# Re-timing of the attention, routing and MLP steps in the static schedule, with an added wait in the input loader

A Trainium2 kernel in raw Bass, reviewed for correctness before it was run.

## The reference

~~~python
import numpy as np
import jax
import jax.numpy as jnp
def _softmax(x, axis=-1):
    return jax.nn.softmax(x, axis=axis)
def _gelu(x):
    return jax.nn.gelu(x, approximate=True)
def _silu(x):
    return jax.nn.silu(x)
def _sigmoid(x):
    return jax.nn.sigmoid(x)
def _layernorm(x, axis=-1, eps=1e-05):
    m = jnp.mean(x, axis=axis, keepdims=True)
    v = jnp.var(x, axis=axis, keepdims=True)
    return (x - m) / jnp.sqrt(v + eps)
def _scatter_add(tgt, idx, src, axis=0):
    return tgt.at[idx].add(src)
def _segment_sum(src, seg, n):
    return jax.ops.segment_sum(src, seg, n)
kernel_name = 'mk_xattn_ffn_d1_seqx_r4_939086'
def setup_inputs(seed: int=0):
    np.random.seed(seed)
    _w = jnp.asarray
    def _rec_inputs():
        import jax
        import jax.numpy as jnp
        _rk = jax.random.key(seed)
        x = -0.0002928 + 1 * jax.random.normal(jax.random.fold_in(_rk, 1), (16, 128, 256), jnp.float32)
        _lenS = 128 - jax.random.randint(jax.random.fold_in(_rk, 7), (16,), 0, max(1, 128 // 4) + 1, jnp.int32)
        _lenS2 = 128 - jax.random.randint(jax.random.fold_in(_rk, 8), (16,), 0, max(1, 128 // 4) + 1, jnp.int32)
        _ctx_1024P = jax.random.normal(jax.random.fold_in(_rk, 11), (16, 16, 256), jnp.float32)
        _ctx_1024c = jax.random.dirichlet(jax.random.fold_in(_rk, 511), 0.3 * jnp.ones((16,), jnp.float32), (16, 128))
        _ctx_1024t = jnp.einsum('bsk,bkd->bsd', _ctx_1024c, _ctx_1024P)
        _ctx_1024t = _ctx_1024t * jax.lax.rsqrt(jnp.mean(jnp.square(_ctx_1024t)) + 1e-12) * 0.953939
        ctx_1024 = -1.39393e-06 + 0.999914 * (_ctx_1024t + 0.3 * jax.random.normal(jax.random.fold_in(_rk, 611), (16, 128, 256), jnp.float32))
        return (x, ctx_1024)
    x, ctx_1024 = _rec_inputs()
    def _L0_xattn_setup():
        import jax, jax.numpy as jnp
        import numpy as np
        D_MODEL = 256
        N_HEAD = 16
        D_HEAD = D_MODEL // N_HEAD
        key = jax.random.key(seed)
        ks = jax.random.split(key, 6)
        B, L, M = (2, 512, 512)
        q = jax.random.normal(ks[0], (B, L, D_MODEL), dtype=jnp.float32)
        kv = jax.random.normal(ks[1], (B, L, D_MODEL), dtype=jnp.float32)
        mem = jax.random.normal(ks[2], (B, M, D_MODEL), dtype=jnp.float32)
        s = 1.0 / np.sqrt(D_MODEL)
        w_q = jax.random.normal(ks[3], (D_MODEL, D_MODEL), dtype=jnp.float32) * s
        w_kv = jax.random.normal(ks[4], (D_MODEL, 2 * D_HEAD), dtype=jnp.float32) * s
        w_concat = jax.random.normal(ks[5], (D_MODEL, D_MODEL), dtype=jnp.float32) * s
        return {'q': q, 'kv': kv, 'mem': mem, 'w_q': w_q, 'w_kv': w_kv, 'w_concat': w_concat}
    _L0_xattn_all = _L0_xattn_setup()
    _L0_xattn_in = {k: v for k, v in _L0_xattn_all.items() if k in ('w_q', 'w_kv', 'w_concat')}
    del _L0_xattn_all
    def _L0_ffn_setup():
        import math
        import jax, jax.numpy as jnp
        import numpy as np
        HIDDEN = 256
        INTER = 1024
        EXPERTS = 8
        B, T = (4, 512)
        EPS = 1e-12
        CAP_FACTOR = 1.0
        MIN_CAP = 4
        def layer_norm(x, g, b, eps=EPS):
            m = jnp.mean(x, axis=-1, keepdims=True)
            v = jnp.var(x, axis=-1, keepdims=True)
            return (x - m) * jax.lax.rsqrt(v + eps) * g + b
        def top1_gate(x, wg, capacity):
            logits = x @ wg
            gates = jax.nn.softmax(logits, axis=-1)
            E = wg.shape[-1]
            idx = jnp.argmax(gates, axis=-1)
            mask1 = jax.nn.one_hot(idx, E, dtype=gates.dtype)
            locations = jnp.cumsum(mask1, axis=0) - mask1
            mask1 = mask1 * (locations < capacity).astype(gates.dtype)
            gates1_s = jnp.sum(gates * mask1, axis=-1)
            loc_s = jnp.sum(locations * mask1, axis=-1).astype(jnp.int32)
            loc_oh = jax.nn.one_hot(loc_s, capacity, dtype=gates.dtype)
            combine = gates1_s[:, None, None] * mask1[:, :, None] * loc_oh[:, None, :]
            dispatch = jax.lax.stop_gradient((combine > 0).astype(x.dtype))
            return (combine, dispatch)
        key = jax.random.key(seed)
        ks = jax.random.split(key, 8)
        s = 0.02
        return {'x': jax.random.normal(ks[0], (B, T, HIDDEN), jnp.float32), 'attn_nw': jnp.ones((HIDDEN,), jnp.float32), 'attn_nb': jnp.zeros((HIDDEN,), jnp.float32), 'wg': jax.random.normal(ks[1], (HIDDEN, EXPERTS), jnp.float32) * s, 'inter_w': jax.random.normal(ks[2], (EXPERTS, HIDDEN, INTER), jnp.float32) * s, 'inter_b': jnp.zeros((EXPERTS, INTER), jnp.float32), 'output_w': jax.random.normal(ks[3], (EXPERTS, INTER, HIDDEN), jnp.float32) * s, 'output_b': jnp.zeros((EXPERTS, HIDDEN), jnp.float32), 'res_inter_w': jax.random.normal(ks[4], (HIDDEN, INTER), jnp.float32) * s, 'res_inter_b': jnp.zeros((INTER,), jnp.float32), 'res_output_w': jax.random.normal(ks[5], (INTER, HIDDEN), jnp.float32) * s, 'res_output_b': jnp.zeros((HIDDEN,), jnp.float32), 'res_coef': jax.random.normal(ks[6], (HIDDEN, 2), jnp.float32) * s}
    _L0_ffn_all = _L0_ffn_setup()
    _L0_ffn_in = {k: v for k, v in _L0_ffn_all.items() if k in ('attn_nw', 'attn_nb', 'wg', 'inter_w', 'inter_b', 'output_w', 'output_b', 'res_inter_w', 'res_inter_b', 'res_output_w', 'res_output_b', 'res_coef')}
    del _L0_ffn_all
    return {'x': x, 'ctx_1024': ctx_1024, 'L0_xattn_w_q': _L0_xattn_in['w_q'], 'L0_xattn_w_kv': _L0_xattn_in['w_kv'], 'L0_xattn_w_concat': _L0_xattn_in['w_concat'], 'L0_ffn_attn_nw': _L0_ffn_in['attn_nw'], 'L0_ffn_attn_nb': _L0_ffn_in['attn_nb'], 'L0_ffn_wg': _L0_ffn_in['wg'], 'L0_ffn_inter_w': _L0_ffn_in['inter_w'], 'L0_ffn_inter_b': _L0_ffn_in['inter_b'], 'L0_ffn_output_w': _L0_ffn_in['output_w'], 'L0_ffn_output_b': _L0_ffn_in['output_b'], 'L0_ffn_res_inter_w': _L0_ffn_in['res_inter_w'], 'L0_ffn_res_inter_b': _L0_ffn_in['res_inter_b'], 'L0_ffn_res_output_w': _L0_ffn_in['res_output_w'], 'L0_ffn_res_output_b': _L0_ffn_in['res_output_b'], 'L0_ffn_res_coef': _L0_ffn_in['res_coef']}
def reference(x, ctx_1024, L0_xattn_w_q, L0_xattn_w_kv, L0_xattn_w_concat, L0_ffn_attn_nw, L0_ffn_attn_nb, L0_ffn_wg, L0_ffn_inter_w, L0_ffn_inter_b, L0_ffn_output_w, L0_ffn_output_b, L0_ffn_res_inter_w, L0_ffn_res_inter_b, L0_ffn_res_output_w, L0_ffn_res_output_b, L0_ffn_res_coef):
    import jax
    import jax.numpy as jnp
    def _L0_xattn_ref(q, kv, mem, w_q, w_kv, w_concat):
        import jax, jax.numpy as jnp
        import numpy as np
        D_MODEL = 256
        N_HEAD = 16
        D_HEAD = D_MODEL // N_HEAD
        B, L, D = q.shape
        c = jnp.concatenate([mem, kv], axis=1)
        qh = (q @ w_q).reshape(B, L, N_HEAD, D_HEAD).transpose(0, 2, 1, 3)
        kvp = c @ w_kv
        k, v = (kvp[..., :D_HEAD], kvp[..., D_HEAD:])
        attn_score = jnp.einsum('bhid,bjd->bhij', qh, k) / np.sqrt(D_HEAD)
        attn_prob = jax.nn.softmax(attn_score, axis=-1)
        out = jnp.einsum('bhij,bjd->bhid', attn_prob, v)
        out = out.transpose(0, 2, 1, 3).reshape(B, L, D)
        return out @ w_concat
    def _L0_ffn_ref(x, attn_nw, attn_nb, wg, inter_w, inter_b, output_w, output_b, res_inter_w, res_inter_b, res_output_w, res_output_b, res_coef):
        import math
        import jax, jax.numpy as jnp
        import numpy as np
        HIDDEN = 256
        INTER = 1024
        EXPERTS = 8
        B, T = (4, 512)
        EPS = 1e-12
        CAP_FACTOR = 1.0
        MIN_CAP = 4
        def layer_norm(x, g, b, eps=EPS):
            m = jnp.mean(x, axis=-1, keepdims=True)
            v = jnp.var(x, axis=-1, keepdims=True)
            return (x - m) * jax.lax.rsqrt(v + eps) * g + b
        def top1_gate(x, wg, capacity):
            logits = x @ wg
            gates = jax.nn.softmax(logits, axis=-1)
            E = wg.shape[-1]
            idx = jnp.argmax(gates, axis=-1)
            mask1 = jax.nn.one_hot(idx, E, dtype=gates.dtype)
            locations = jnp.cumsum(mask1, axis=0) - mask1
            mask1 = mask1 * (locations < capacity).astype(gates.dtype)
            gates1_s = jnp.sum(gates * mask1, axis=-1)
            loc_s = jnp.sum(locations * mask1, axis=-1).astype(jnp.int32)
            loc_oh = jax.nn.one_hot(loc_s, capacity, dtype=gates.dtype)
            combine = gates1_s[:, None, None] * mask1[:, :, None] * loc_oh[:, None, :]
            dispatch = jax.lax.stop_gradient((combine > 0).astype(x.dtype))
            return (combine, dispatch)
        Bx, Tx, M = x.shape
        S = Bx * Tx
        E = wg.shape[-1]
        capacity = max(MIN_CAP, math.ceil(S / E * CAP_FACTOR))
        residual = x.reshape(S, M)
        attn_out = layer_norm(residual, attn_nw, attn_nb)
        combine, dispatch = top1_gate(attn_out, wg, capacity)
        dispatched = jnp.einsum('sec,sm->ecm', dispatch, attn_out)
        h = jax.nn.gelu(jnp.einsum('ecm,emi->eci', dispatched, inter_w) + inter_b[:, None, :], approximate=True)
        expert_out = jnp.einsum('eci,eim->ecm', h, output_w) + output_b[:, None, :]
        moe_out = jnp.einsum('sec,ecm->sm', combine, expert_out)
        rh = jax.nn.gelu(attn_out @ res_inter_w + res_inter_b, approximate=True)
        res_mlp_out = rh @ res_output_w + res_output_b
        coef = jax.nn.softmax(attn_out @ res_coef, axis=-1)
        out = res_mlp_out * coef[:, :1] + moe_out * coef[:, 1:]
        out = out + residual
        return out.reshape(Bx, Tx, M)
    x = x + _L0_xattn_ref(_layernorm(x, axis=-1), ctx_1024, ctx_1024, L0_xattn_w_q, L0_xattn_w_kv, L0_xattn_w_concat)
    x = x + _L0_ffn_ref(_layernorm(x, axis=-1), L0_ffn_attn_nw, L0_ffn_attn_nb, L0_ffn_wg, L0_ffn_inter_w, L0_ffn_inter_b, L0_ffn_output_w, L0_ffn_output_b, L0_ffn_res_inter_w, L0_ffn_res_inter_b, L0_ffn_res_output_w, L0_ffn_res_output_b, L0_ffn_res_coef)
    return x
_drawn_inputs = setup_inputs
def setup_inputs(seed=0):
    import zlib
    import numpy as np
    out = dict(_drawn_inputs(seed))
    spreads = {'L0_ffn_attn_nw': (1.0, 0.6),
     'L0_ffn_attn_nb': (0.0, 0.8),
     'L0_ffn_inter_b': (0.0, 0.8),
     'L0_ffn_output_b': (0.0, 0.8),
     'L0_ffn_res_inter_b': (0.0, 0.8),
     'L0_ffn_res_output_b': (0.0, 0.96)}
    factors = {'L0_ffn_wg': 8.0,
     'L0_ffn_inter_w': 8.0,
     'L0_ffn_output_w': 8.0,
     'L0_ffn_res_coef': 6.85,
     'L0_ffn_res_inter_w': 2.911}
    for name, (base, spread) in spreads.items():
        noise = np.random.default_rng([zlib.crc32(name.encode()), seed]).standard_normal(out[name].shape)
        drawn = base * np.exp(spread * noise) if base else spread * noise
        out[name] = jnp.asarray(drawn.astype(out[name].dtype))
    for name, factor in factors.items():
        out[name] = (out[name] * factor).astype(out[name].dtype)
    return out
~~~

## The kernel before

This version passed the check below.

Parts that the change does not touch are left out, as marked.

~~~python
import concourse.bass as bass
from concourse import mybir
from contextlib import ExitStack
def xattn_moe_ffn_kernel(nc, x, ctx, w_q, w_kv, w_c, nw, nb, wg, inter_w, inter_b, output_w, output_b,
                         res_inter_w, res_inter_b, res_output_w, res_output_b, res_coef, out):
    f32 = mybir.dt.float32
    bf16 = mybir.dt.bfloat16
    u32 = mybir.dt.uint32
    ALU = mybir.AluOpType
    ACT = mybir.ActivationFunctionType
    AX = mybir.AxisListType.X
    P = 128
    NBATCH, L, D = x.shape
    S = NBATCH * L
    DH = w_kv.shape[1] // 2
    NH = D // DH
    E, _, F = inter_w.shape
    KC = D // P
    FC = F // P
    T = 2
    UT = T * P
    U = S // UT
    CAP = -(-S // E)
    assert CAP == UT and L == P and KC == 2
    N = U + E
    REP = 6
    QPART = (0, 0, 0, 1, 1, 2)
    KPART = (0, 1, 2, 0, 1, 0)
    KS = REP * DH
    NG = E + 2
    G = 4 * T
    HG = NH // 4
    C2 = FC // 2
    NAO = 3
    NPS = 8
    SETS = 4
    SCALE = float(DH) ** -0.5
    ROW = D + 2
    R_RES, R_NW, R_NB = E * FC, E * FC + FC, E * FC + FC + KC
    NVEC = R_NB + KC
    x_v = x.rearrange("(u t) p d -> u p t d", t=T)
    ctx_v = ctx.rearrange("(u t) p d -> u p t d", t=T)
    out_v = out.rearrange("(b p) d -> b p d", p=P)
    dram_q = nc.dram_tensor("dram_q", [2, 3, D, UT], bf16).ap()
    disp = nc.dram_tensor("dispatched", [E * CAP + S, ROW], f32).ap()
    PERIOD = 32.0
    steps = []
    def add(time, *step):
        steps.append((time, len(steps), step))
    add(-200, "small")
    for u in range(U):
        own = PERIOD * u
        front = own - 2 * PERIOD if u != 1 else -30.0 - 24.0
        if u >= 1:
            add(front - PERIOD - 4, "load", u)
        add(front + 10, "ln1", u)
        add(front + 11, "xn", u)
        add(front + 24.1, "ctxT", u)
        add(front + 24.5, "xT", u)
        add(front + 25.0, "kv", u)
        add(front + 26.5, "q", u)
        add(front + 27.0, "vt", u)
        add(front + 27.2, "stack", u)
        for g, phase in enumerate((16.0, 16.1, 18.0, 18.1, 19.5, 21.0, 21.5, 22.0)):
            add(own - PERIOD + phase, "A", u, g)
        add(own - PERIOD + 24.0, "M", u)
        for g in range(G):
            add(own + 1.9 * g, "B", u, g)
            add(own + 1.9 * (g + 2) + 0.3, "PV", u, g)
        for b in range(T):
            add(own + 1.9 * (4 * b + 3 + 2) + 0.4, "o", u, b)
        add(own + 19.6, "oT", u)
        add(own + 20.8, "proj", u)
        add(own + 21.4, "ln2", u)
        add(own + 26.0, "core", u)
        add(own + 28.0, "gate", u)
        add(own + 30.0, "loc", u)
        add(own + PERIOD + 15.0 if u + 1 < U else own + 30.1, "gw", u)
        mlp = own + PERIOD
        for c, phase in enumerate((17.6, 19.0, 20.9, 22.5)):
            add(mlp + phase, "up", u, c)
        mlp += PERIOD
        for t in range(T):
            for q in range(4):
                add(mlp + 1.9 * (4 * t + q) + 0.6, "down", u, t, q)
    add(-180, "wload", -1)
    add(2 * PERIOD, "wload", 0)
    add(3 * PERIOD, "wload", 1)
    add(U * PERIOD + 0.1, "wload", 2)
    add(U * PERIOD + 0.2, "wload", 3)
    for e in range(E):
        own = (U + 1) * PERIOD + 16.0 * (e + 1)
        add((U + 1) * PERIOD + 8.3 if e == 0 else own - 8.0, "ein", e)
        for c, phase in enumerate((0.0, 4.0, 8.0, 12.0)):
            add(own + phase, "up", U + e, c)
        for t in range(T):
            for q in range(4):
                add(own + 16.0 + 1.0 + 8.0 * t + 0.1 * q, "down", U + e, t, q)
        if e + SETS < E:
            add(own + 16.0 + 12.5, "wload", e + SETS)
    add((U + E + 4) * PERIOD, "end")
    plan = [step for _, _, step in sorted(steps)]
    with ExitStack() as ex:
        def sb(name, shape, dt, stack=ex):
            return stack.enter_context(nc.sbuf_tensor(name, shape, dt))
        ident = sb("ident", [P, P], f32)
        tri = sb("tri", [P, P], bf16)
        ones = sb("ones", [P, P], bf16)
        past = sb("past", [P, NBATCH], f32)
        tokid = sb("tokid", [P, NBATCH], f32)
        desc = sb("desc", [P, T, E], f32)
        zrow = sb("zrow", [P, 2 * T, ROW], f32)
        mhalf = sb("mhalf", [P, T, 2], f32)
        vrow = sb("vrow", [NVEC, P], f32)
        vecT = sb("vecT", [P, NVEC], f32)
        resb = sb("resb", [P, D], f32)
        rbias = sb("rbias", [P, D], f32)
        xs = sb("xs", [P, NBATCH, D], f32)
        stats = sb("stats", [P, NBATCH, 6], f32)
        mv1 = sb("mv1", [P, NBATCH, 2], f32)
        va1 = sb("va1", [P, NBATCH], f32)
        rs1 = sb("rs1", [P, NBATCH], f32)
        mv2 = sb("mv2", [P, NBATCH, 2], f32)
        va2 = sb("va2", [P, NBATCH, 2], f32)
        yy = sb("yy", [P, NBATCH, 2], f32)
        oneplus = sb("oneplus", [P, NBATCH], f32)
        mrs = sb("mrs", [P, NBATCH], f32)
        coef0 = sb("coef0", [P, NBATCH], f32)
        slot = sb("slot", [P, NBATCH], u32)
        core = sb("core", [P, 2, T, ROW], f32)
        ao = sb("ao", [P, NAO, KC, UT], f32)
        h = sb("h", [P, 2, FC, UT], f32)
        yrow = sb("yrow", [P, 2, T, D], f32)
        ytmp = sb("ytmp", [P, T, D], f32)
        w1r = sb("w1r", [P, KC, F], f32)
        w2r = sb("w2r", [P, FC, D], f32)
        w1e = [sb(f"w1e{i}", [P, KC, F], f32) for i in range(2)]
        w2e = [sb(f"w2e{i}", [P, FC, D], f32) for i in range(2)]
        wg_raw = sb("wg_raw", [P, KC, NG], f32)
        gmax = sb("gmax", [P, T, 2], f32)
        gd = sb("gd", [P, 2, T, NG], f32)
        ge = sb("ge", [P, T, NG], f32)
        gkey = sb("gkey", [P, T, E], f32)
        gkm = sb("gkm", [P, T], f32)
        onehot = sb("onehot", [P, T, E], bf16)
        running = sb("running", [P, NBATCH + 1, E], bf16)
        gsum = sb("gsum", [P, T, 2], f32)
        grec = sb("grec", [P, T, 2], f32)
        gbase = sb("gbase", [P, T], f32)
        gloc = sb("gloc", [P, T, E], f32)
        gl = sb("gl", [P, T], f32)
        gkeep = sb("gkeep", [P, 2, T], f32)
        gs0 = sb("gs0", [P, T], f32)
        gs1 = sb("gs1", [P, T], f32)
        gw = sb("gw", [P, T], f32)
        att = ex.enter_context(ExitStack())
        ctxs = sb("ctxs", [P, 2, T, D], f32, att)
        xn = sb("xn", [P, T, D], f32, att)
        ctxT = sb("ctxT", [P, KC, UT], f32, att)
        xT = sb("xT", [P, KC, UT], f32, att)
        wq = sb("wq", [P, KC, D], f32, att)
        wkv = sb("wkv", [P, KC, 64], f32, att)
        wc = sb("wc", [P, KC, D], f32, att)
        qres = sb("qres", [P, KC, UT], f32, att)
        qpart = sb("qpart", [P, 3, KC, UT], bf16, att)
        kv32 = sb("kv32", [64, UT], f32, att)
        kres = sb("kres", [DH, UT], f32, att)
        kpart = sb("kpart", [DH, 3, UT], bf16, att)
        v32 = sb("v32", [P, 2, T, DH + 1], f32, att)
        qstack = sb("qstack", [KS + 2, 2, NH, UT], bf16, att)
        kstack = sb("kstack", [KS + 2, 2, UT], bf16, att)
        smax = sb("smax", [P, T * NH], f32, att)
        nmax = sb("nmax", [T * NH, 2, P], bf16, att)
        p32 = sb("p32", [P, NPS, 4, P], f32, att)
        o_rec = sb("o_rec", [P, T, NH], f32, att)
        o_rows = sb("o_rows", [P, T, D], f32, att)
        oT_s = sb("oT", [P, KC, UT], f32, att)
        att.close()
        w1e += [sb(f"w1e{i}", [P, KC, F], f32) for i in range(2, SETS)]
        w2e += [sb(f"w2e{i}", [P, FC, D], f32) for i in range(2, SETS)]
        drow = sb("drow", [P, E, T, ROW], f32)
        rowid = sb("rowid", [P, E, T], u32)
        outb = sb("outb", [P, E, D], f32)
        def weights(n):
            return (w1r, w2r) if n < U else (w1e[(n - U) % SETS], w2e[(n - U) % SETS])
        def two(a):
            return a[:, :].rearrange("p (k t) -> p k t", k=KC)
        mbank = [ex.enter_context(nc.psum_tensor(f"mbank{i}", [P, 512], f32)) for i in range(2)]
        sbank = [ex.enter_context(nc.psum_tensor(f"sbank{i}", [P, 512], f32)) for i in range(2)]
        ubank = [ex.enter_context(nc.psum_tensor(f"ubank{i}", [P, 2, UT], f32)) for i in range(2)]
        pbank = [ex.enter_context(nc.psum_tensor(f"pbank{i}", [P, NH, 32], f32)) for i in range(2)]
        sems = {}
        def sem(name):
            if name not in sems:
                sems[name] = ex.enter_context(nc.semaphore(name))
            return sems[name]
        RING = {"m": mbank, "s": sbank, "u": ubank, "p": pbank}
        FREED = {
            "vec": ("vec_ready", lambda: 1),
            "ctxT": ("ctx_copied", lambda u: u + 1), "xT": ("x_copied", lambda u: u + 1),
            "q": ("q_resid", lambda u: u + 1), "kv": ("kv_copied", lambda u: u + 1),
            "vt": ("v_ready", lambda u: u + 1), "M": ("m_split", lambda u: u + 1),
            "oT": ("oT_copied", lambda u: u + 1), "proj": ("x1_ready", lambda u: u + 1),
            "cT": ("ao_ready", lambda n: n + 1), "lg": ("gate_read", lambda u: u + 1),
            "loc": ("loc_read", lambda u: u + 1), "down": ("down_read", lambda n, t: T * n + t + 1),
            "A": ("a_read", lambda u, g: G * u + g + 1), "B": ("b_exp", lambda u, g: G * u + g + 1),
            "up": ("gelu_done", lambda n, c: 2 * (C2 * n + c + 1)),
            "PV": ("o_ready", lambda u, b: T * u + b + 1),
        }
        def uses(kind, *k):
            if kind == "small":
                return [("m", "vec")]
            if kind in ("ctxT", "xT", "q", "kv", "vt", "M", "oT", "proj", "loc"):
                return [("m", kind) + k]
            if kind == "core":
                return [("m", "cT") + k]
            if kind == "ein":
                return [("m", "cT", U + k[0])]
            if kind == "gate":
                return [("m", "lg") + k]
            if kind == "down":
                return [("m", "down") + k[:2]] if k[2] == 0 else []
            if kind in ("A", "B"):
                return [("s", kind) + k]
            if kind == "up":
                return [("u", "up") + k]
            if kind == "PV":
                return [("p", "PV", k[0], k[1] // HG)] if k[1] % HG == 0 else []
            return []
        place, before_it, held = {}, {}, {ring: [] for ring in RING}
        for step in plan:
            for ring, *key in uses(*step):
                key, line = tuple(key), held[ring]
                place[key] = RING[ring][len(line) % 2]
                before_it[key] = line[-2] if len(line) >= 2 else None
                line.append(key)
        block = ex.enter_context(nc.Block())
        @block.sync
        def _(sp):
            def small():
                sp.dma_start(xs[:, 0:T, :], x_v[0]).then_inc(sem("x_in0"), 16)
                sp.dma_start(ctxs[:, 0, :, :], ctx_v[0]).then_inc(sem("ctx_in0"), 16)
                sp.wait_ge(sem("wkv_zero"), 1)
                for part in range(2):
                    sp.dma_start(wkv[:, :, 32 * part:32 * part + DH],
                                 w_kv[:, part * DH:(part + 1) * DH].rearrange("(k p) n -> p k n", p=P))\
                      .then_inc(sem("wkv_in"), 16)
                sp.dma_start(wq[:, :, :], w_q.rearrange("(k p) n -> p k n", p=P)).then_inc(sem("wq_in"), 16)
                sp.dma_start(xs[:, T:2 * T, :], x_v[1]).then_inc(sem("x_in1"), 16)
                sp.dma_start(ctxs[:, 1, :, :], ctx_v[1]).then_inc(sem("ctx_in1"), 16)
                sp.dma_start(vrow[0:R_RES, :], inter_b.rearrange("e (c p) -> (e c) p", p=P)).then_inc(sem("vec_in"), 16)
                sp.dma_start(vrow[R_RES:R_NW, :], res_inter_b.rearrange("(c p) -> c p", p=P))\
                  .then_inc(sem("vec_in"), 16)
                sp.dma_start(vrow[R_NW:R_NB, :], nw.rearrange("(c p) -> c p", p=P)).then_inc(sem("vec_in"), 16)
                sp.dma_start(vrow[R_NB:NVEC, :], nb.rearrange("(c p) -> c p", p=P)).then_inc(sem("vec_in"), 16)
            def late():
                sp.dma_start(wc[:, :, :], w_c.rearrange("(k p) n -> p k n", p=P)).then_inc(sem("wc_in"), 16)
                sp.dma_start(wg_raw[:, :, 0:E], wg.rearrange("(k p) n -> p k n", p=P)).then_inc(sem("wg_in"), 16)
                sp.dma_start(wg_raw[:, :, E:NG], res_coef.rearrange("(k p) n -> p k n", p=P))\
                  .then_inc(sem("wg_in"), 16)
                sp.dma_start(resb[:, :], res_output_b.partition_broadcast(P)).then_inc(sem("resb_in"), 16)
                sp.wait_ge(sem("zrow_ready"), 3)
                for b in range(E // 2):
                    sp.dma_start(disp[b * 2 * CAP:(b + 1) * 2 * CAP, :].rearrange("(t p) d -> p t d", p=P),
                                 zrow[:, :, :]).then_inc(sem("disp_zero"), 16)
                sp.dma_start(out[S:S + 2 * CAP, :].rearrange("(t p) d -> p t d", p=P), zrow[:, :, 0:D])\
                  .then_inc(sem("acc_out"), 16)
            def load(u):
                if u == 1:
                    return
                sp.dma_start(xs[:, T * u:T * u + T, :], x_v[u]).then_inc(sem(f"x_in{u % 2}"), 16)
                sp.wait_ge(sem("ctxT_done"), u - 1)
                sp.dma_start(ctxs[:, u % 2, :, :], ctx_v[u]).then_inc(sem(f"ctx_in{u % 2}"), 16)
            def wload(e):
                if e < 0:
                    late()
                if e == 2:
                    sp.wait_ge(sem("x1_ready"), U)
                if e >= SETS:
                    sp.wait_ge(sem("down_done"), T * (U + e - SETS + 1))
                w1, w2 = weights(U + e if e >= 0 else 0)
                src1 = res_inter_w if e < 0 else inter_w[e]
                src2 = res_output_w if e < 0 else output_w[e]
                came = sem("wr_in" if e < 0 else f"we_in{e % SETS}")
                sp.dma_start(w1[:, :, :], src1.rearrange("(k p) f -> p k f", p=P)).then_inc(came, 16)
                sp.dma_start(w2[:, :, :], src2.rearrange("(c p) d -> p c d", p=P)).then_inc(came, 16)
            def stack(u):
                r = u % 2
                sp.wait_ge(sem("q_parts"), u + 1)
                if u >= 2:
                    sp.wait_ge(sem(f"stack_in{r}"), 12 * 16 * (u // 2))
                sp.dma_start(dram_q[r].rearrange("a (m p) t -> p a m t", p=P), qpart[:, :, :, :])\
                  .then_inc(sem("q_spill"), 16)
                sp.wait_ge(sem("k_parts"), u + 1)
                if u >= 2:
                    sp.wait_ge(sem("b_done"), G * (u - 1))
                for i, part in enumerate(KPART):
                    sp.dma_start(kstack[i * DH:(i + 1) * DH, r, :], kpart[:, part, :])\
                      .then_inc(sem(f"stack_in{r}"), 16)
                sp.wait_ge(sem("q_spill"), 16 * (u + 1))
                for i, part in enumerate(QPART):
                    sp.dma_start(qstack[i * DH:(i + 1) * DH, r, :, :],
                                 dram_q[r, part].rearrange("(h d) t -> d h t", d=DH))\
                      .then_inc(sem(f"stack_in{r}"), 16)
            def maxima(u):
                sp.wait_ge(sem("m_split"), u + 1)
                for b in range(T):
                    for part in range(2):
                        sp.dma_start(qstack[KS + part:KS + part + 1, u % 2, :, b * P:(b + 1) * P],
                                     nmax[b * NH:(b + 1) * NH, part, :]).then_inc(sem(f"m_in{u % 2}"), 16)
            def expert_in(e):
                if e == 0:
                    for r in range(2):
                        sp.wait_ge(sem(f"disp_in{r}"), 16 * T * U // 2)
                sp.dma_start(drow[:, e, :, :], disp[e * CAP:(e + 1) * CAP, :].rearrange("(t p) d -> p t d", p=P))\
                  .then_inc(sem(f"drow_in{e}"), 16)
                sp.dma_start(outb[:, e, :], output_b[e].partition_broadcast(P)).then_inc(sem(f"outb_in{e}"), 16)
            def down(n, t, q):
                if n < U and q == 3:
                    sp.wait_ge(sem("down_read"), T * n + t + 1)
                    sp.dma_start(out_v[T * n + t], xs[:, T * n + t, :]).then_inc(sem("acc_out"), 16)
            def end():
                sp.wait_ge(sem("acc_out"), 16 * (NBATCH + 1))
            calls = {"small": small, "load": load, "wload": wload, "stack": stack, "M": maxima, "ein": expert_in,
                     "down": down, "end": end}
            for step in plan:
                if step[0] in calls:
                    calls[step[0]](*step[1:])
        @block.gpsimd
        def _(pool):
            done = [0]
            def own(ins):
                done[0] += 1
                ins.then_inc(sem("pool_step"), 1)
                pool.wait_ge(sem("pool_step"), done[0])
            def small():
                own(pool.memset(ident[:, :], 0.0))
                pool.affine_select(out=ident[:, :], in_=ident[:, :], compare_op=ALU.not_equal, fill=1.0, base=0,
                                   pattern=[[-1, P]], channel_multiplier=1).then_inc(sem("ident_ready"), 1)
                own(pool.memset(mhalf[:, :, :], -0.5))
                own(pool.memset(tri[:, :], 1.0))
                pool.affine_select(out=tri[:, :], in_=tri[:, :], compare_op=ALU.is_gt, fill=0.0, base=0,
                                   pattern=[[1, P]], channel_multiplier=-1).then_inc(sem("route_const"), 1)
                pool.memset(ones[:, :], 1.0).then_inc(sem("route_const"), 1)
                pool.memset(running[:, 0, :], 0.0).then_inc(sem("route_const"), 1)
                pool.iota(past[:, :], [[P, NBATCH]], base=E * CAP, channel_multiplier=1,
                          allow_small_or_imprecise_dtypes=True).then_inc(sem("route_const"), 1)
                own(pool.iota(tokid[:, :], [[P, NBATCH]], base=0, channel_multiplier=1,
                              allow_small_or_imprecise_dtypes=True))
                pool.iota(desc[:, :, :], [[0, T], [-1, E]], base=E, channel_multiplier=0,
                          allow_small_or_imprecise_dtypes=True).then_inc(sem("route_const"), 1)
                pool.memset(zrow[:, :, 0:D], 0.0).then_inc(sem("zrow_ready"), 1)
                pool.iota(zrow[:, :, D], [[P, 2 * T]], base=S, channel_multiplier=1,
                          allow_small_or_imprecise_dtypes=True).then_inc(sem("zrow_ready"), 1)
                pool.memset(zrow[:, :, D + 1], 0.0).then_inc(sem("zrow_ready"), 1)
            def ln1(u):
                c = slice(T * u, T * u + T)
                pool.wait_ge(sem("ln1_var"), u + 1)
                own(pool.tensor_tensor(rs1[:, c], va1[:, c], mhalf[:, :, 0], ALU.pow))
            def norm_x(u):
                if u >= 1:
                    pool.wait_ge(sem("xT_done"), u)
                for t in range(T):
                    i = T * u + t
                    ins = pool.tensor_scalar(xn[:, t, :], xs[:, i, :], mv1[:, i, 0:1], rs1[:, i:i + 1],
                                             ALU.subtract, ALU.mult)
                ins.then_inc(sem("xn_ready"), 1)
            def k_parts(u):
                pool.wait_ge(sem("kv_copied"), u + 1)
                if u >= 1:
                    pool.wait_ge(sem(f"stack_in{(u - 1) % 2}"), 12 * 16 * ((u - 1) // 2 + 1))
                own(pool.tensor_copy(kpart[:, 0, :], kv32[0:DH, :]))
                own(pool.tensor_tensor(kres[:, :], kv32[0:DH, :], kpart[:, 0, :], ALU.subtract))
                own(pool.tensor_copy(kpart[:, 1, :], kres[:, :]))
                pool.tensor_tensor(kpart[:, 2, :], kres[:, :], kpart[:, 1, :], ALU.subtract).then_inc(sem("k_parts"), 1)
            def ln2(u):
                c = slice(T * u, T * u + T)
                pool.wait_ge(sem("ln2_var"), u + 1)
                pool.tensor_tensor(yy[:, c, :], va2[:, c, :], mhalf[:, :, :], ALU.pow).then_inc(sem("ln2_pow"), 1)
            def residual(u):
                c = slice(T * u, T * u + T)
                pool.wait_ge(sem("ln2_pow"), u + 1)
                if u >= 2:
                    pool.wait_ge(sem(f"disp_in{u % 2}"), 16 * T * (u // 2))
                pool.tensor_copy(core[:, u % 2, :, D], tokid[:, c]).then_inc(sem("tokid_ready"), 1)
                pool.tensor_scalar(oneplus[:, c], yy[:, c, 0], 1.0, None, ALU.add)
                own(pool.tensor_tensor(mrs[:, c], yy[:, c, 0], mv2[:, c, 0], ALU.mult))
                pool.wait_ge(sem("core_ready"), u + 1)
                for i in range(T * u, T * u + T):
                    own(pool.tensor_scalar(xs[:, i, :], xs[:, i, :], oneplus[:, i:i + 1], mrs[:, i:i + 1],
                                           ALU.mult, ALU.subtract))
            def combine(u):
                pool.wait_ge(sem("slot_ready"), u + 1)
                pool.wait_ge(sem("tokid_ready"), u + 1)
                if u == 0:
                    pool.wait_ge(sem("disp_zero"), 16 * (E // 2))
                    pool.wait_ge(sem("resb_in"), 16)
                for t in range(T):
                    i = T * u + t
                    pool.indirect_dma_start(out=disp[:, :], in_=core[:, u % 2, t, :], in_offset=None,
                                            out_offset=bass.IndirectOffsetOnAxis(ap=slot[:, i:i + 1], axis=0))\
                        .then_inc(sem(f"disp_in{u % 2}"), 16)
                for i in range(T * u, T * u + T):
                    own(pool.tensor_scalar(rbias[:, :], resb[:, :], coef0[:, i:i + 1], None, ALU.mult))
                    pool.tensor_tensor(xs[:, i, :], xs[:, i, :], rbias[:, :], ALU.add).then_inc(sem("xs_ready"), 1)
                    pool.wait_ge(sem("xs_ready"), i + 1)
            def down(n, t, q):
                e = n - U
                if e < 0 or q < 3:
                    return
                if e == 0 and t == 0:
                    pool.wait_ge(sem("acc_out"), 16 * (NBATCH + 1))
                if e >= 1:
                    pool.wait_ge(sem(f"y_out{t}"), 16 * e)
                pool.wait_ge(sem("rowid_ready"), e + 1)
                pool.wait_ge(sem("y_ready"), T * e + t + 1)
# ... lines 417 to 419 left out
            def end():
                for t in range(T):
                    pool.wait_ge(sem(f"y_out{t}"), 16 * E)
            calls = {"small": small, "ln1": ln1, "xn": norm_x, "kv": k_parts, "ln2": ln2, "core": residual,
                     "gw": combine, "down": down, "end": end}
            for step in plan:
                if step[0] in calls:
                    calls[step[0]](*step[1:])
        @block.tensor
        def _(pe):
# ... lines 430 to 452 left out
            def tr_ctx(u):
                pe.wait_ge(sem("ident_ready"), 1)
                pe.wait_ge(sem(f"ctx_in{u % 2}"), 16 * (u // 2 + 1))
                transposes(claim("ctxT", u), ctxs[:, u % 2, :, :], "ctxT_done")
            def tr_x(u):
                pe.wait_ge(sem("xn_ready"), u + 1)
                transposes(claim("xT", u), xn, "xT_done")
            def kv(u):
                if u == 0:
                    pe.wait_ge(sem("wkv_in"), 32)
                b = claim("kv", u)
                pe.wait_ge(sem("ctx_copied"), u + 1)
                product(b[0:64, 0:UT], chunks(wkv), chunks(ctxT)).then_inc(sem("kv_done"), 1)
            def q(u):
                if u == 0:
# ... lines 468 to 470 left out
                for m in range(KC):
                    last = product(b[:, m * UT:(m + 1) * UT], chunks(wq, slice(m * P, (m + 1) * P)), chunks(xT))
                last.then_inc(sem("q_done"), 1)
            def vt(u):
# ... lines 475 to 501 left out
            def weigh(u, g):
# ... lines 503 to 512 left out
                last.then_inc(sem("pv_done"), 1)
            def oT(u):
                b = claim("oT", u)
                pe.wait_ge(sem("o_ready"), T * (u + 1))
                transposes(b, o_rows, "oT_done")
            def proj(u):
                if u == 0:
                    pe.wait_ge(sem("wc_in"), 16)
                b = claim("proj", u)
                pe.wait_ge(sem("oT_copied"), u + 1)
                for t in range(T):
                    last = product(b[:, t * D:(t + 1) * D], chunks(oT_s, slice(t * P, (t + 1) * P)), chunks(wc))
                last.then_inc(sem("proj_done"), 1)
            def cT(u):
                b = claim("cT", u)
                pe.wait_ge(sem("core_ready"), u + 1)
                transposes(b, core[:, u % 2, :, 0:D], "cT_done")
            def lg(u):
                if u == 0:
# ... lines 532 to 537 left out
                last.then_inc(sem("lg_done"), 1)
            def loc(u):
                b = claim("loc", u)
                if u == 0:
                    pe.wait_ge(sem("route_const"), 5)
# ... lines 543 to 566 left out
            def down(n, t, q):
# ... lines 568 to 575 left out
                if q == 3:
                    last.then_inc(sem("down_done"), 1)
            calls = {"small": small, "ctxT": tr_ctx, "xT": tr_x, "kv": kv, "q": q, "vt": vt, "A": score_max,
                     "M": max_rows, "B": scores_T, "PV": weigh, "oT": oT, "proj": proj, "core": cT, "gate": lg,
                     "loc": loc, "ein": ein, "up": up, "down": down}
            for step in plan:
                if step[0] in calls:
                    calls[step[0]](*step[1:])
        @block.scalar
        def _(act):
            def copy(dst, src, scale=1.0):
                return nc.scalar.activation(dst, src, ACT.Copy, scale=scale)
            def ctx_copy(u):
                act.wait_ge(sem("ctxT_done"), u + 1)
                if u >= 1:
                    act.wait_ge(sem("kv_done"), u)
                copy(ctxT[:, :, :], two(place["ctxT", u])).then_inc(sem("ctx_copied"), 1)
            def x_copy(u):
                act.wait_ge(sem("xT_done"), u + 1)
                if u >= 1:
                    act.wait_ge(sem("q_done"), u)
                copy(xT[:, :, :], two(place["xT", u])).then_inc(sem("x_copied"), 1)
            def kv_copy(u):
                act.wait_ge(sem("kv_done"), u + 1)
                if u >= 1:
                    act.wait_ge(sem("k_parts"), u)
                    act.wait_ge(sem("v_done"), u)
                copy(kv32[:, :], place["kv", u][0:64, 0:UT]).then_inc(sem("kv_copied"), 1)
            def q_first(u):
                act.wait_ge(sem("q_done"), u + 1)
# ... lines 606 to 613 left out
            def scores_T(u, g):
# ... lines 615 to 618 left out
                nc.scalar.activation(p32[:, k % NPS, :, :], place["B", u, g][:, :].rearrange("p (h t) -> p h t", h=4),
                                     ACT.Exp, scale=SCALE).then_inc(sem("b_exp"), 1)
            def oT(u):
                act.wait_ge(sem("oT_done"), u + 1)
                if u >= 1:
                    act.wait_ge(sem("proj_done"), u)
                copy(oT_s[:, :, :], two(place["oT", u])).then_inc(sem("oT_copied"), 1)
            def affine(n):
                act.wait_ge(sem("cT_done"), n + 1)
# ... lines 628 to 642 left out
            def up(n, c):
# ... lines 644 to 647 left out
                for j in range(2):
                    f = 2 * c + j
                    col = (R_RES if n < U else (n - U) * FC) + f
                    nc.scalar.activation(h[:, n % 2, f, :], place["up", n, c][:, j, :], ACT.Gelu_apprx_tanh,
                                         bias=vecT[:, col:col + 1]).then_inc(sem("gelu_done"), 1)
            calls = {"ctxT": ctx_copy, "xT": x_copy, "kv": kv_copy, "q": q_first, "M": max_rows, "B": scores_T,
                     "oT": oT, "core": affine, "ein": lambda e: affine(U + e), "gw": gate_exp, "up": up}
            for step in plan:
                if step[0] in calls:
                    calls[step[0]](*step[1:])
        @block.vector
        def _(dve):
            V = nc.vector
# ... lines 661 to 682 left out
            def ln1(u):
                c = slice(T * u, T * u + T)
                dve.wait_ge(sem(f"x_in{u % 2}"), 16 * (u // 2 + 1))
                norm_stats(mv1, u)
                V.tensor_scalar(va1[:, c], mv1[:, c, 1], 1e-5, None, ALU.add).then_inc(sem("ln1_var"), 1)
                if u == 0:
                    vectors()
# ... lines 690 to 713 left out
            def o(u, b):
# ... lines 715 to 719 left out
                V.tensor_tensor(o_rows[:, b, :].rearrange("p (h d) -> p h d", d=DH), bank[:, :, 0:DH],
                                o_rec[:, b, :].unsqueeze(2).broadcast_to([P, NH, DH]), ALU.mult)\
                    .then_inc(sem("o_ready"), 1)
            def proj(u):
                c = slice(T * u, T * u + T)
                dve.wait_ge(sem("proj_done"), u + 1)
                V.tensor_tensor(xs[:, c, :], xs[:, c, :], place["proj", u][:, :].rearrange("p (t d) -> p t d", t=T),
                                ALU.add).then_inc(sem("x1_ready"), 1)
            def ln2(u):
                c = slice(T * u, T * u + T)
                dve.wait_ge(sem("x1_ready"), u + 1)
# ... lines 731 to 734 left out
            def normed(u):
# ... lines 736 to 738 left out
                for t in range(T):
                    i = T * u + t
                    ins = V.tensor_scalar(core[:, u % 2, t, 0:D], xs[:, i, :], mv2[:, i, 0:1], yy[:, i, 1:2],
                                          ALU.subtract, ALU.mult)
                ins.then_inc(sem("core_ready"), 1)
            def gate(u):
                if u == 0:
                    dve.wait_ge(sem("route_const"), 5)
# ... lines 747 to 770 left out
            def place_rows(u):
                i = T * u
                dve.wait_ge(sem("onehot_ready"), u + 1)
                dve.wait_ge(sem("loc_done"), u + 1)
                b = place["loc", u][:, 0:T * E].rearrange("p (t e) -> p t e", t=T)
                V.tensor_tensor(gloc[:, :, :], b, onehot[:, :, :], ALU.mult).then_inc(sem("loc_read"), 1)
                dve.wait_ge(sem("loc_read"), u + 1)
# ... lines 778 to 782 left out
            def gate_weight(u):
# ... lines 784 to 788 left out
                own(V.tensor_tensor(coef0[:, i:i + T], ge[:, :, E], grec[:, :, 1], ALU.mult))
                n = own(V.tensor_tensor(gw[:, :], ge[:, :, E + 1], grec[:, :, 1], ALU.mult))
                V.tensor_tensor(gs0[:, :], grec[:, :, 0], gkeep[:, u % 2, :], ALU.mult).then_inc(sem("ge_read"), 1)
                after(n)
                dve.wait_ge(sem("ge_read"), u + 1)
                V.tensor_tensor(core[:, u % 2, :, D + 1], gw[:, :], gs0[:, :], ALU.mult).then_inc(sem("slot_ready"), 1)
            def rowids(e):
                dve.wait_ge(sem(f"drow_in{e}"), 16)
                V.tensor_copy(rowid[:, e, :], drow[:, e, :, D]).then_inc(sem("rowid_ready"), 1)
            def down(n, t, q):
# ... lines 799 to 802 left out
                if n < U:
                    i = T * n + t
                    dve.wait_ge(sem("xs_ready"), i + 1)
                    V.scalar_tensor_tensor(out=xs[:, i, :], in0=b, scalar=coef0[:, i:i + 1], in1=xs[:, i, :],
                                           op0=ALU.mult, op1=ALU.add).then_inc(sem("down_read"), 1)
                else:
                    e = n - U
                    if t == 0:
# ... lines 811 to 817 left out
            calls = {"small": small, "ln1": ln1, "q": q_rest, "vt": vt, "A": score_max, "M": max_rows, "o": o,
                     "proj": proj, "ln2": ln2, "core": normed, "gate": gate, "loc": place_rows, "gw": gate_weight,
                     "ein": rowids, "down": down}
            for step in plan:
                if step[0] in calls:
                    calls[step[0]](*step[1:])
_INS = ['x', 'ctx_1024', 'L0_xattn_w_q', 'L0_xattn_w_kv', 'L0_xattn_w_concat', 'L0_ffn_attn_nw', 'L0_ffn_attn_nb',
        'L0_ffn_wg', 'L0_ffn_inter_w', 'L0_ffn_inter_b', 'L0_ffn_output_w', 'L0_ffn_output_b', 'L0_ffn_res_inter_w',
        'L0_ffn_res_inter_b', 'L0_ffn_res_output_w', 'L0_ffn_res_output_b', 'L0_ffn_res_coef']
def kernel(**inputs):
# ... lines 828 to 833 left out
    for name in _INS:
        a = _np.ascontiguousarray(inputs[name])
        arrays[f"in_{name}"] = a
        args.append(nc.dram_tensor(f"in_{name}", a.shape, _mybir.dt.from_np(a.dtype), kind="ExternalInput").ap())
    nb, l, d = inputs['x'].shape
    args.append(nc.dram_tensor("out_rows", (nb * l + 512, d), _mybir.dt.float32, kind="ExternalOutput").ap())
# ... lines 840 to 843 left out
~~~

## The change

The kernel runs a fixed plan, sorted by a nominal time per step, and every engine follows it in that order. This version moves the context and x transposes and the K and Q projections earlier in each 32-unit window. It puts the score-maximum step after them, pulls in the output projection and second layer norm, and spreads the residual-MLP steps. Stacking of the split Q and K now follows the next input load, and the loader waits for an earlier layer norm before it reuses that tile's load semaphore.

~~~diff
--- before.py
+++ after.py
@@ -54,31 +54,31 @@
         if u >= 1:
             add(front - PERIOD - 4, "load", u)
         add(front + 10, "ln1", u)
         add(front + 11, "xn", u)
-        add(front + 24.1, "ctxT", u)
-        add(front + 24.5, "xT", u)
-        add(front + 25.0, "kv", u)
-        add(front + 26.5, "q", u)
+        add(front + 23.0, "ctxT", u)
+        add(front + 23.4, "xT", u)
+        add(front + 23.8, "kv", u)
+        add(front + 24.8, "q", u)
         add(front + 27.0, "vt", u)
-        add(front + 27.2, "stack", u)
-        for g, phase in enumerate((16.0, 16.1, 18.0, 18.1, 19.5, 21.0, 21.5, 22.0)):
+        add(front + 28.5, "stack", u)
+        for g, phase in enumerate((16.0, 16.1, 18.0, 18.1, 19.8, 21.0, 21.5, 22.0)):
             add(own - PERIOD + phase, "A", u, g)
-        add(own - PERIOD + 24.0, "M", u)
+        add(own - PERIOD + 26.1, "M", u)
         for g in range(G):
             add(own + 1.9 * g, "B", u, g)
             add(own + 1.9 * (g + 2) + 0.3, "PV", u, g)
         for b in range(T):
             add(own + 1.9 * (4 * b + 3 + 2) + 0.4, "o", u, b)
-        add(own + 19.6, "oT", u)
-        add(own + 20.8, "proj", u)
-        add(own + 21.4, "ln2", u)
-        add(own + 26.0, "core", u)
-        add(own + 28.0, "gate", u)
-        add(own + 30.0, "loc", u)
-        add(own + PERIOD + 15.0 if u + 1 < U else own + 30.1, "gw", u)
+        add(own + 19.0, "oT", u)
+        add(own + 20.0, "proj", u)
+        add(own + 20.4, "ln2", u)
+        add(own + 25.0, "core", u)
+        add(own + 27.0, "gate", u)
+        add(own + 31.0, "loc", u)
+        add(own + PERIOD + 15.0 if u + 1 < U else own + 31.1, "gw", u)
         mlp = own + PERIOD
-        for c, phase in enumerate((17.6, 19.0, 20.9, 22.5)):
+        for c, phase in enumerate((17.6, 19.1, 20.9, 27.1)):
             add(mlp + phase, "up", u, c)
         mlp += PERIOD
         for t in range(T):
             for q in range(4):
@@ -267,8 +267,9 @@
                   .then_inc(sem("acc_out"), 16)
             def load(u):
                 if u == 1:
                     return
+                sp.wait_ge(sem("ln1_var"), u - 1)
                 sp.dma_start(xs[:, T * u:T * u + T, :], x_v[u]).then_inc(sem(f"x_in{u % 2}"), 16)
                 sp.wait_ge(sem("ctxT_done"), u - 1)
                 sp.dma_start(ctxs[:, u % 2, :, :], ctx_v[u]).then_inc(sem(f"ctx_in{u % 2}"), 16)
             def wload(e):
~~~

## The check

The check is the build for the chip, then a run in the instruction-level simulator with its race detector on. The run must end, and the outputs must be finite and agree with the reference within bounds. The ways it can end:

A. it passes
B. a data race: two accesses to the same memory (SBUF, PSUM or DRAM) that nothing orders, a PSUM bank conflict among them
C. a semaphore race: a wait that different increments can meet, or an increment or clear that is not ordered with a wait and can change what the wait sees
D. deadlock or hang: instructions wait on each other for ever, whether the build finds the cycle, the simulator stops, or the run times out
E. NaN or inf turns up in an output or on the way
F. wrong values: finite, but they differ from the reference by more than the check allows
G. a read of memory that was never written or still holds another tile's data, or an access out of bounds
H. the build refuses the kernel: no space, an operand or instruction that the hardware rules do not allow, or a check of the builder such as low-precision accumulation
I. the chip stops the program with an error

## The review, before the run

**New order.** In window k (U = 8) the later part is: A0–A3(k+1) around PV7, o1 and up0; oT(k) 19.0; up1; A4; proj 20.0; ln2 20.4; up2; A5–A7; ctxT, xT, kv, q of k+2 at 23.0–24.8; core(k) 25.0; M(k+1) 26.1; gate(k) and vt(k+2) 27.0; up3(k-1) 27.1; load(k+4) 28.0; stack(k+2) 28.5; loc(k) 31.0. The tie at 27.0 is exact and goes by insertion index, so gate comes first on every engine.

**Deadlock.** All engines walk one plan, so, waits inside one step apart, only a wait on a later plan step could close a cycle.
- The one forward wait found in the visible code is old. `pool.wait_ge(sem("xT_done"), u)` in xn(1) at -43 waits for xT(0) at -40.6. 11 placeholder removed
- load(u) at 32u-100 waits for ln1(u-2) at 32u-118 and ctxT(u-2) at 32u-105. At start-up load(2) at -36 follows ln1(0) at -54 and ctxT(0) at -41. load(3) at -4 follows ln1(1) at -44 and ctxT(1) at -31.
- stack(0) at -35.5 now follows load(2), but precedes kv(1) at -30.2, where Pool waits for `stack_in0`, and q(1) at -29.2.

**m ring.** In steady state the order is down0, down1, oT, proj, ctxT, xT, kv, q, cT, M, lg, vt, loc.
- Each claim waits for the claim two back: ctxT on `oT_copied`, xT on `x1_ready`, cT on `kv_copied`, M on `q_resid`, lg on `ao_ready`, vt on `m_split`, loc on `gate_read`.
- The next window's down0 waits on `v_ready` and down1 on `loc_read`. Each release belongs to an earlier plan step.
- `place` and `before_it` come from the same plan, so bank choices follow the reorder.
- The only other m claim between a down(n,t,0) and its down(n,t,3) is that of ein(0) at 296.3, after down(7,1,0), and it waits for down(7,0), so an open accumulation never blocks its own release.
- The short windows 6 and 7 also close: in window 7, lg waits for proj and loc for cT.
- The s, u and p rings keep their own sequences.

**Load semaphores, the place deserving least trust.** Formerly stack(u-2) ran before load(u) on SP, and its `q_parts` wait proved that x tile u-2 had landed. Moving stack after load removes that proof. `sp.wait_ge(sem("ln1_var"), u - 1)` restores it: ln1(u-2) has already passed its `x_in{u%2}` wait. `ctx_in` keeps its `ctxT_done` wait, which also protects the `ctxs` slot.

**Reused buffers.**
- `qpart`: M(k+1) no longer precedes q(k+2), so its ordering cannot protect the spill. But q(1) always ran before A(0), so q must already carry its own protection against the spill.
- `kpart`: Pool waits for all 12 stack DMAs. `kv32`: ACT waits for `k_parts` and `v_done`.
- `qstack`, `kstack`: stack waits for `b_done` of tile u-2. The maxima rows follow from that same SP wait and `m_split`.
- `ao`: core(n+1) now precedes up(n,3), but three slots separate n from n+1, and up(n-2) finished two windows earlier.
- `h`: up(n,3) at phase 27.1 still precedes down(n) in the next window; the other slot belongs to n-1.
- `onehot`, `gd`, `gkeep`: loc(u) still precedes gate(u+1), and the last gw at 31.1 follows loc at 31.0.
- `core`: the scatter of u-2 is issued before core(u), and Pool waits for `disp_in`.
- Late weights over the attention space: wload(2) at 256.1 waits for all eight `x1_ready`; the moved M(7) and stack(7) finish long before.

**Adjacent dependent work.** proj and ln2 are now closer on Vector, but ln2 explicitly waits for `x1_ready`. normed follows Pool's `ln2_pow`; gate and vt touch different buffers.

**Shapes and numerics.** No shape, dtype or accumulation order changes. The added wait uses an existing semaphore. The omitted bodies leave some risk of an implied ordering that was not visible.

A 0.90, B 0.04, C 0.02, D 0.02, E 0.002, F 0.008, G 0.005, H 0.003, I 0.002.
Forecast: A.

## The result

The version passed the check. It also gave the right result on a Trainium2 chip.

## An earlier try

An earlier version of this change failed with a semaphore race:

~~~text
SemaphoreRace: SP (I-76) increments semaphore 100:x_in0 from 16 to 32 and is not ordered after DVE (I-3460)'s wait for it >= 16, which can be met by SP (I-52) (incremented it to 16) and also by this update: on hardware the wait may pass after either.
~~~

From that version to this one:

~~~diff
--- before.py
+++ after.py
@@ -262,18 +262,19 @@
                 sp.wait_ge(sem("zrow_ready"), 3)
                 for b in range(E // 2):
                     sp.dma_start(disp[b * 2 * CAP:(b + 1) * 2 * CAP, :].rearrange("(t p) d -> p t d", p=P),
                                  zrow[:, :, :]).then_inc(sem("disp_zero"), 16)
                 sp.dma_start(out[S:S + 2 * CAP, :].rearrange("(t p) d -> p t d", p=P), zrow[:, :, 0:D])\
                   .then_inc(sem("acc_out"), 16)
             def load(u):
                 if u == 1:
                     return
+                sp.wait_ge(sem("ln1_var"), u - 1)
                 sp.dma_start(xs[:, T * u:T * u + T, :], x_v[u]).then_inc(sem(f"x_in{u % 2}"), 16)
                 sp.wait_ge(sem("ctxT_done"), u - 1)
                 sp.dma_start(ctxs[:, u % 2, :, :], ctx_v[u]).then_inc(sem(f"ctx_in{u % 2}"), 16)
             def wload(e):
                 if e < 0:
                     late()
                 if e == 2:
                     sp.wait_ge(sem("x1_ready"), U)
                 if e >= SETS:
~~~

## Which parts matter

Each of these was run through the same check:

- the change without its part at lines 58 to 66 (from `add(front + 24.1, "ctxT", u)`) of the kernel before: passed the check
- the change without its part at lines 72 to 80 (from `add(own + 19.6, "oT", u)`) of the kernel before: passed the check
- the change without its part at lines 271 to 271 (from `sp.dma_start(xs[:, T * u:T * u + T, :], x_v[u]).then_inc(sem(f"x_in{u `) of the kernel before: failed with a semaphore race ("SemaphoreRace: SP (I-76) increments semaphore 100:x_in0 from 16 to 32 and is not ordered after DVE (I-3460)'s wait for it >= 16, which can be met by SP (I-52) (incremented it to 16) and also by this update: on hardware the wait may pass after either.")

## Why

**The loader's semaphore decides this version.** `x_in0` counts the even tiles: `small` raises it to 16 for tile 0, and load(2) raises it to 32. On Vector, ln1 waits with `dve.wait_ge(sem(f"x_in{u % 2}"), 16 * (u // 2 + 1))`, so ln1(0) waits for 16. Either increment can satisfy that wait unless load(2) is held until the wait has passed or until SP knows that tile 0 has landed.

Before the change, plan order held it. For every u except 3, whose stack(1) has its own start-up time, stack(u-2) stood at 32u-100.8 and load(u) at 32u-100. stack waits on `q_parts`, and behind that lies a chain through xT (`xn_ready`) and Pool's `ln1_var` wait back to ln1(u-2). For those u the new phase 28.5 puts stack(u-2) at 32u-99.5, after the load. For u = 2 the times are -35.5 and -36.

The earlier try kept the old loader, and the detector reported `x_in0` going from 16 to 32 against a wait for 16. Counting the increments makes that load(2) against ln1(0). The same change without the new wait failed with the same message.

**Why the added line is enough.** `sp.wait_ge(sem("ln1_var"), u - 1)` stands ahead of the x DMA. ln1 increments `ln1_var` once per trip, on Vector, after its own `x_in` wait. A count of u-1 therefore means ln1(u-2) has passed that wait.

`xs` has its own columns for every tile, so this is a hazard of the count, not of a reused buffer. The Trainium skill's page "DMA: Bandwidth & Descriptors" says why it matters: when two DMAs in flight share a semaphore, early engine completions of the later one can fill the count before the earlier one has landed.

Small slips here (not run): a threshold of u-2 would be 0 at load(2) and order nothing. A threshold of u+1 would make SP wait for the ln1 that needs this very load. Placing the wait after the x DMA would leave the race.

**No cycle.** The wait always looks back in the plan: ln1(0) at -54 before load(2) at -36, ln1(1) at -44 before load(3) at -4, and then ln1(u-2) at 32u-118 before load(u) at 32u-100.

**Which trips needed it.** By reading alone (not run), perhaps only load(2). stack(1) at -25.5 still precedes load(3) at -4. For u of 4 and more, SP passes M(u-3) at 32u-101.9, and Tensor reaches that M only after xT(u-2) at 32u-104.6. The second argument relies on `m_split` following Tensor's M, as the FREED table implies; its body is left out.

**PSUM rings.** `place` and `before_it` are built from the same sorted plan that every engine walks, so the bank and the release to wait for move with the steps. The exact tie of gate(k) and vt(k+2) at 32k+27.0 is broken by `len(steps)`, identically everywhere.

**Moved steps.** Leaving out lines 58 to 66, or lines 72 to 80, passes, so neither group needs the other.
- M(k+1) at 32k+26.1 now follows q(k+2) at 32k+24.8. On SP it still follows stack(k+1), whose `sp.wait_ge(sem("b_done"), G * (u - 1))` protects the `qstack` slot.
- up(n,3) at 32(n+1)+27.1 still precedes down(n), which starts at 32(n+2)+0.6.
- For the last tile gw moved to 31.1 together with loc at 31.0. Left at 30.1 it would run before loc, and `gate_weight` reads `gkeep`, which appears to come from loc. That slip was not run.

**Not settled.** The protection of `qpart`, `nmax` and `gkeep` lies partly in lines left out; for those the passing run is the evidence. No part smaller than these three was tried alone.

## On a chip

A simulator pass leaves open how DMA completions actually fall in time on a chip; here the version also gave the right result on a Trainium2 chip. That partial completions can satisfy a shared count rests on the DMA page of the Trainium skill; no chip run of the racing try is shown, so whether it would have gone wrong there is open.

## The review in hindsight

The review was right, and the deciding step was "Moving stack after load removes that proof." It saw that an unrelated wait inside stack had been ordering the load semaphore, and that the added `ln1_var` wait replaces it. The earlier try and the run without that line show that the order is lost without the new wait, and the passing run shows that the wait restores it; that stack had supplied it before rests on reading the plan.

One flaw is real: the sentence is stated for every tile. Placing each trip shows that stack(1) at -25.5 still precedes load(3) at -4. For later tiles the moved M(u-3), at 32u-101.9, appears to supply the ordering again. The clear gap is load(2), the trip the tool message counts out to. The verdict does not change.

## What to carry to other kernels

When steps in a static plan are moved, look for waits that ordered something else by accident: an engine's earlier wait may be the only thing keeping a later DMA's increment behind a reader's wait. For each semaphore shared by successive loads, find the line that holds load k+1 until every wait for load k has passed, or until its issuer knows that load k has landed, and check it trip by trip, the first reuse included. If plan order was that proof, replace it with an explicit wait on something the reader signals after its own wait, ahead of the DMA, with the count worked out. That orders the count; where the loads also reuse a buffer, check separately that its readers have finished.
